# A change to a kernel

A Trainium2 kernel in Tile for eight cores. Each change is traced through the code before it is run; then its result is given, and at the end why.

## The inputs

From the reference program:

~~~python
kernel_name = 'mk_vit_tower_postln_d1_tok_img1024_r4_1ee1a2'
~~~

The reference program's inputs, by name, type and shape, before any split over the cores:

~~~text
x: bfloat16 [64, 3, 96, 96]
L0_tok_W: bfloat16 [256, 768]
L0_tok_b: bfloat16 [256]
L0_tok_cls_token: bfloat16 [1, 1, 256]
L0_tok_pos_enc: bfloat16 [1, 37, 256]
L0_attn_W_in: bfloat16 [1024, 256]
L0_attn_conv_w: bfloat16 [512, 1, 4]
L0_attn_conv_b: bfloat16 [512]
L0_attn_W_x: bfloat16 [33, 512]
L0_attn_W_dt: bfloat16 [512, 1]
L0_attn_b_dt: bfloat16 [512]
L0_attn_A_log: bfloat16 [512, 16]
L0_attn_D_param: bfloat16 [512]
L0_attn_W_out: bfloat16 [256, 512]
L0_ffn_gate_w: bfloat16 [32, 256]
L0_ffn_expert_gate: bfloat16 [32, 128, 256]
L0_ffn_expert_up: bfloat16 [32, 128, 256]
L0_ffn_expert_down: bfloat16 [32, 256, 128]
L0_ffn_shared_gate_w: bfloat16 [128, 256]
L0_ffn_shared_up_w: bfloat16 [128, 256]
L0_ffn_shared_down_w: bfloat16 [256, 128]
~~~

## The kernel

This version passes the check below.

~~~python
import concourse.bass as bass
import concourse.tile as tile
from concourse import mybir
F32 = mybir.dt.float32
F32R = mybir.dt.float32r
BF = mybir.dt.bfloat16
AF = mybir.ActivationFunctionType
OP = mybir.AluOpType
AX = mybir.AxisListType
NB, T = 8, 37
NT = NB * T
D, DI, S = 256, 512, 16
E, I = 32, 128
GROUPS = [(0, 4), (4, 8)]
NG = 4 * T
UNITS = [(0, 3), (3, 3), (6, 2), (8, 3), (11, 3), (14, 2)]
def input_shard_spec():
    return {"x": (("core_a", "core_b", "hbm"), None, None, None)}
def kernel(tc, ins, outs):
    nc = tc.nc
    ins = {k: v[tuple(slice(None) for _ in v.shape)] for k, v in ins.items()}
    out = outs[0][:, :, :]
    P = 128
    ctx = []
    def pool(**kw):
        cm = tc.tile_pool(**kw)
        p = cm.__enter__()
        ctx.append(cm)
        return p
    cst = pool(name="cst", bufs=1)
    drp = pool(name="drp", bufs=1, space=bass.MemoryType.DRAM)
    ps = pool(name="ps", bufs=2, space=bass.MemoryType.PSUM)
    psd = pool(name="psd", bufs=3, space=bass.MemoryType.PSUM)
    psy = pool(name="psy", bufs=2, space=bass.MemoryType.PSUM)
    psa = pool(name="psa", bufs=1, space=bass.MemoryType.PSUM)
    dap = pool(name="dap", bufs=1)
    fs = pool(name="fs", bufs=1)
    frc = tc.tile_pool(name="fr", bufs=1)
    fr = frc.__enter__()
    tags = {id(ps): "mm", id(psd): "dbu", id(psy): "y", id(psa): "acc"}
    rot = {"cyc": [ps, psd, psy, psd, ps, psd, psy, psa], "i": 0}
    def psum(shape, dt=F32, p=None):
        if p is None:
            p = rot["cyc"][rot["i"] % len(rot["cyc"])]
            rot["i"] += 1
        full = [128, 512] if dt == F32 else [128, 1024]
        tag = tags[id(p)]
        t = p.tile(full, dt, tag=tag, name=tag)
        n = 1
        for k in shape[1:]:
            n *= k
        v = t[0:shape[0], 0:n]
        if len(shape) == 3:
            v = v.rearrange("p (a b) -> p a b", b=shape[2])
        elif len(shape) == 4:
            v = v.rearrange("p (a b c) -> p a b c", b=shape[2], c=shape[3])
        return v
    mm = nc.tensor.matmul
    man = tc.manual_schedule()
    man.__enter__()
    x = ins["x"]
    idf = cst.tile([P, P], F32, name="idf")
    nc.vector.memset(idf[:], 0.0)
    nc.gpsimd.affine_select(out=idf[:], in_=idf[:], compare_op=OP.not_equal, fill=1.0, base=0,
                            pattern=[[-1, P]], channel_multiplier=1)
    xs = fr.tile([96, 3, 8, 96], BF, name="xs")
    for c in range(3):
        nc.sync.dma_start(out=xs[:, c].rearrange("p i w -> p (i w)"),
                          in_=x[:, c].rearrange("b (r i) w -> b r (i w)", i=8))
    cvr = fr.tile([P, 4, 4], BF, name="cvr")
    alog = fr.tile([P, 4, 16], BF, name="alog")
    wxs = fr.tile([33, 512], BF, name="wxs")
    sm = [fr.tile([P, 4], BF, name="sm%d" % j) for j in range(4)]
    def vec(n):
        a = ins[n]
        return a.rearrange("(k p) o -> p (k o)", p=P) if len(a.shape) == 2 else a.rearrange("(k p) -> p k", p=P)
    posb = fr.tile([97, 256], BF, name="posb")
    nc.vector.memset(posb[:], 0.0)
    with nc.allow_non_contiguous_dma("small per-channel vectors"):
        nc.scalar.dma_start(out=alog[:], in_=ins["L0_attn_A_log"].rearrange("(k p) s -> p k s", p=P))
        nc.gpsimd.dma_start(out=cvr[:], in_=ins["L0_attn_conv_w"].rearrange("(k p) o c -> p k (o c)", p=P))
        nc.gpsimd.dma_start(out=posb[0:37, :], in_=ins["L0_tok_pos_enc"][0])
        nc.gpsimd.dma_start(out=posb[64:65, :], in_=ins["L0_tok_b"].unsqueeze(0))
        nc.gpsimd.dma_start(out=posb[96:97, :], in_=ins["L0_tok_cls_token"][0])
        nc.gpsimd.dma_start(out=wxs[:], in_=ins["L0_attn_W_x"][:, :])
        nc.gpsimd.dma_start(out=sm[0][:], in_=vec("L0_attn_conv_b"))
        nc.gpsimd.dma_start(out=sm[1][:], in_=vec("L0_attn_W_dt"))
        nc.gpsimd.dma_start(out=sm[2][:], in_=vec("L0_attn_b_dt"))
        nc.gpsimd.dma_start(out=sm[3][:], in_=vec("L0_attn_D_param"))
    tokWT = fr.tile([P, 6, 256], BF, name="tokWT")
    winT = fr.tile([P, 2, 1024], BF, name="winT")
    woT = cst.tile([P, 4, 256], BF, name="woT")
    gwT = cst.tile([P, 2, 32], BF, name="gwT")
    nc.sync.dma_start_transpose(out=tokWT[:], in_=ins["L0_tok_W"][:, :])
    nc.sync.dma_start_transpose(out=winT[:], in_=ins["L0_attn_W_in"][:, :])
    nc.sync.dma_start_transpose(out=woT[:], in_=ins["L0_attn_W_out"][:, :])
    nc.sync.dma_start_transpose(out=gwT[:], in_=ins["L0_ffn_gate_w"][:, :])
    wgT = cst.tile([P, 2, 33, 128], BF, name="wgT")
    wuT = cst.tile([P, 2, 33, 128], BF, name="wuT")
    wdT = cst.tile([P, 33, 256], BF, name="wdT")
    EC = 4
    wjobs = []
    for e0 in range(0, E, EC):
        for w, n in ((wgT, "L0_ffn_expert_gate"), (wuT, "L0_ffn_expert_up")):
            wjobs.append((w[:, :, e0:e0 + EC, :].rearrange("p k e i -> p k (e i)"),
                          ins[n][e0:e0 + EC].rearrange("e i d -> (e i) d")))
        wjobs.append((wdT[:, e0:e0 + EC, :].rearrange("p e d -> p (e d)").unsqueeze(1),
                      ins["L0_ffn_expert_down"][e0:e0 + EC].rearrange("e d i -> (e d) i")))
    wjobs.append((wgT[:, :, 32, :], ins["L0_ffn_shared_gate_w"][:, :]))
    wjobs.append((wuT[:, :, 32, :], ins["L0_ffn_shared_up_w"][:, :]))
    wjobs.append((wdT[:, 32:33, :], ins["L0_ffn_shared_down_w"][:, :]))
    def wload(k):
        for _ in range(k):
            o_, i_ = wjobs.pop(0)
            nc.sync.dma_start_transpose(out=o_, in_=i_)
    wload(8)
    nhalf = cst.tile([P, 2], F32, name="nhalf")
    nc.gpsimd.memset(nhalf[:], -0.5)
    zb = fr.tile([P, 512], BF, name="zb")
    nc.vector.memset(zb[:], 0.0)
    pwm = psum([P, 512], F32, psa)
    def warm(n, cols=512):
        for _ in range(n):
            mm(pwm[:, 0:cols], lhsT=zb[:, 0:P], rhs=zb[:, 0:cols], start=True, stop=True, skip_group_check=True)
    warm(7)
    idb = cst.tile([P, P], BF, name="idb")
    nc.vector.tensor_copy(idb[:], idf[:])
    xdh = fr.tile([P, 2, 8, 40], BF, name="xdh")
    xdl = fr.tile([P, 2, 8, 40], BF, name="xdl")
    for t_ in (xdh, xdl):
        nc.vector.memset(t_[:].rearrange("p a b t -> p (a b) t")[:, :, 0:3], 0.0)
    oh = fr.tile([97, 8, 37], BF, name="oh")
    nc.vector.memset(oh[:], 0.0)
    nc.vector.tensor_copy(oh[0:37], idb[0:37, 0:37].unsqueeze(1).to_broadcast([37, 8, 37]))
    nc.vector.memset(oh[64:65, :, 1:37], 1.0)
    nc.vector.memset(oh[96:97, :, 0:1], 1.0)
    wxBC = fr.tile([P, 4, P], BF, name="wxBC")
    nc.vector.memset(wxBC[:], 0.0)
    A = cst.tile([P, 4, 16], F32, name="A")
    nc.scalar.activation(A[:], alog[:], AF.Exp)
    dmy = fr.tile([P, 2], F32, name="dmy")
    dA0 = [dap.tile([P, 1, 8, NG], F32, tag="dS", name="dS", bufs=2) for _ in range(2)]
    dAJ = {(dt, hf): dap.tile([P, 2, 8, NG], F32, tag="dJ", name="dJ", bufs=4) for dt in (1, 2) for hf in range(2)}
    for t_ in dA0 + list(dAJ.values()):
        nc.gpsimd.memset(t_[:].rearrange("p g s n -> p (g s n)").rearrange("p (x t) -> p x t", t=T)[:, :, 0:1], 0.0)
    maskT = fs.tile([111, 37, 16], BF, name="maskT")
    nc.gpsimd.memset(maskT[:], 0.0)
    for k in range(3):
        nc.gpsimd.affine_select(out=maskT[:], in_=maskT[:], compare_op=OP.not_equal, fill=1.0, base=-37 * k,
                                pattern=[[-1, 37], [0, 16]], channel_multiplier=1)
    xT = fr.tile([P, 6, 48, 6], BF, name="xT")
    xr = fr.tile([96, 3, 6, 8, 16], BF, name="xr")
    cv = fr.tile([P, 4, 4], F32, name="cv")
    dconv = fr.tile([P, 8, P], BF, name="dconv")
    for c in range(3):
        nc.vector.tensor_copy(xr[:, c], xs[:, c].rearrange("p i (n j) -> p n i j", j=16))
    nc.vector.tensor_copy(cv[:], cvr[:])
    for c in range(3):
        pt = psum([P, 6, 96], BF)
        for nw in range(6):
            nc.tensor.transpose(pt[:, nw, :], xr[:, c, nw].rearrange("p i j -> p (i j)"), idb[0:96, 0:96])
        src = pt.rearrange("p n (m q) -> p q m n", q=2)
        nc.scalar.copy(xT[:, 2 * c], src[:, 0])
        nc.vector.tensor_copy(xT[:, 2 * c + 1], src[:, 1])
    nc.scalar.activation(dmy[:], idf[:, 0:2], AF.Silu)
    h0h = cst.tile([P, 2, NT], BF, name="h0h")
    h0l = cst.tile([P, 2, NT], BF, name="h0l")
    for k in range(0, 8):
        nc.vector.tensor_scalar(dconv[:, k, :], idb[:], cv[:, k // 4, k % 4:k % 4 + 1], None, op0=OP.mult)
    for m in range(2):
        ph = psum([P, 8, 37])
        mm(ph, lhsT=posb[:, m * 128:(m + 1) * 128], rhs=oh[:], start=True, stop=False)
        for f in range(6):
            mm(ph[:, :, 1:37], lhsT=tokWT[:, f, m * 128:(m + 1) * 128],
               rhs=xT[:, f].rearrange("p (b h) w -> p b (h w)", b=8), start=False, stop=(f == 5))
        phf = ph.rearrange("p b t -> p (b t)")
        nc.scalar.copy(h0h[:, m], phf)
        nc.vector.tensor_tensor(h0l[:, m], phf, h0h[:, m], op=OP.subtract)
    warm(2)
    def inproj(ms, pools=(None,) * 4):
        pf = [psum([P, 8, 37], F32, pools[i]) for i in range(len(ms))]
        for i_, hh in enumerate((h0h, h0l)):
            for k in range(2):
                for p_, m in zip(pf, ms):
                    mm(p_.rearrange("p b t -> p (b t)"), lhsT=winT[:, k, m * 128:(m + 1) * 128], rhs=hh[:, k],
                       start=(i_ == 0 and k == 0), stop=(i_ == 1 and k == 1))
        return pf
    u = fs.tile([P, 4, NT], F32, name="u")
    uh = cst.tile([P, 4, NT], BF, name="uh")
    ul = cst.tile([P, 4, NT], BF, name="ul")
    smf = cst.tile([P, 4, 4], F32, name="smf")
    pwx = psum([P, 4, 34], BF)
    for k in range(4):
        nc.tensor.transpose(pwx[:, k, 0:33], wxs[:, k * 128:(k + 1) * 128], idb[0:33, 0:33])
    wxT = fr.tile([P, 4, P], BF, name="wxT")
    nc.vector.tensor_copy(wxT[:], pwx[:, :, 0:1].to_broadcast([P, 4, P]))
    nc.vector.tensor_copy(wxBC[:, :, 0:16], pwx[:, :, 1:17])
    nc.vector.tensor_copy(wxBC[:, :, 32:48], pwx[:, :, 17:33])
    p0_, p3_ = inproj([0, 3])
    p1_, p2_ = inproj([1, 2])
    xc = fr.tile([P, 2, 8, 37], F32, name="xc")
    tp = fr.tile([P, 3, 8, 37], F32, name="tp")
    def split(dt, p_):
        nc.scalar.copy(xdh[:, dt, :, 3:40], p_)
        nc.vector.tensor_tensor(xdl[:, dt, :, 3:40], p_, xdh[:, dt, :, 3:40], op=OP.subtract)
    def tap3(k):
        if k == 3:
            nc.vector.tensor_scalar(xc[:, 1], p3_, cv[:, 3, 3:4], None, op0=OP.mult)
        else:
            o_ = xc[:, 1, :, 3 - k:37]
            nc.vector.scalar_tensor_tensor(o_, p3_[:, :, 0:34 + k], cv[:, 3, k:k + 1], o_, op0=OP.mult, op1=OP.add)
    def tap2(k):
        o_ = xc[:, 0] if k == 3 else tp[:, k, :, 3 - k:37]
        nc.scalar.activation(o_, p2_[:, :, 0:34 + k], AF.Copy, scale=cv[:, 2, k:k + 1])
        if k < 3:
            nc.gpsimd.tensor_tensor(xc[:, 0, :, 3 - k:37], xc[:, 0, :, 3 - k:37], o_, op=OP.add)
    split(0, p0_)
    tap3(3)
    tap3(2)
    split(1, p1_)
    tap3(1)
    tap3(0)
    for j in range(4):
        nc.gpsimd.tensor_copy(smf[:, :, j], sm[j][:])
    nc.gpsimd.tensor_scalar(A[:], A[:], -1.0, None, op0=OP.mult)
    pBC = psum([P, NT], F32, psa)
    pdt = psum([P, NT], F32, psy)
    def usplit(dt, src):
        nc.scalar.activation(u[:, dt], src.rearrange("p b t -> p (b t)"), AF.Silu, bias=smf[:, dt, 0:1])
        nc.vector.tensor_copy(uh[:, dt], u[:, dt])
        nc.vector.tensor_tensor(ul[:, dt], u[:, dt], uh[:, dt], op=OP.subtract)
    def conv(dt):
        pc = psum([P, 8, 37], F32, (psd, ps)[dt % 2])
        n = 0
        for xx in (xdh, xdl):
            for k in range(4):
                mm(pc, lhsT=dconv[:, dt * 4 + k, :], rhs=xx[:, dt, :, k:k + 37], start=(n == 0), stop=(n == 7))
                n += 1
        return pc
    def xproj(k, first=False, last=False):
        for i_, uu in enumerate((uh, ul)):
            mm(pBC, lhsT=wxBC[:, k], rhs=uu[:, k], start=(first and i_ == 0), stop=(last and i_ == 1))
            mm(pdt, lhsT=wxT[:, k], rhs=uu[:, k], start=(first and i_ == 0), stop=(last and i_ == 1))
    tap2(3)
    tap2(2)
    pc0 = conv(0)
    pc1 = conv(1)
    usplit(0, pc0)
    tap2(1)
    tap2(0)
    usplit(3, xc[:, 1])
    usplit(1, pc1)
    usplit(2, xc[:, 0])
    xproj(0, True)
    xproj(3)
    xproj(1)
    xproj(2, False, True)
    pzs = inproj([4, 5], (ps, ps))
    nc.scalar.activation(dmy[:], idf[:, 0:2], AF.Softplus)
    delta = cst.tile([P, 4, NT], F32, name="delta")
    CS = fr.tile([48, NT], F32, name="CS")
    BS = fr.tile([16, 8, 3, 37], BF, name="BS")
    pB = pBC[0:16, :].rearrange("p (b t) -> p b t", b=8)
    nc.vector.tensor_copy(BS[:, :, 0, :], pB)
    nc.vector.tensor_tensor(BS[:, :, 2, :], pB, BS[:, :, 0, :], op=OP.subtract)
    nc.vector.tensor_copy(BS[:, :, 1, :], BS[:, :, 0, :])
    nc.scalar.activation(delta[:, 0], pdt, AF.Softplus, bias=smf[:, 0, 2:3], scale=smf[:, 0, 1:2])
    nc.scalar.copy(CS[32:48, :], pBC[32:48, :])
    cdr = drp.tile([16, NT], F32, name="cdr")
    nc.sync.dma_start(out=cdr[:, :], in_=CS[32:48, :])
    Cb = cst.tile([P, 16, NT], F32, name="Cb")
    for s0, s1 in ((0, 2), (2, 6), (6, 11), (11, 16)):
        nc.sync.dma_start(out=Cb[:, s0:s1].rearrange("p s n -> p (s n)"),
                          in_=cdr[s0:s1, :].rearrange("s n -> (s n)").partition_broadcast(P))
    wload(len(wjobs))
    for dt in range(1, 4):
        nc.scalar.activation(delta[:, dt], pdt, AF.Softplus, bias=smf[:, dt, 2:3], scale=smf[:, dt, 1:2])
    pzs += inproj([6], (psy,))
    pBT = psum([111, 8, 16], BF, psd)
    for b in range(8):
        nc.tensor.transpose(pBT[:, b, :], BS[:, b].rearrange("p k t -> p (k t)"), idb[0:16, 0:16])
    pzs += inproj([7], (psa,))
    BT = fs.tile([111, 8, 16], BF, name="BT")
    bd = cst.tile([111, 8, 37, 16], BF, name="bd")
    def mkbd(eng, b):
        eng.tensor_tensor(bd[:, b], maskT[:], BT[:, b].unsqueeze(1).to_broadcast([111, 37, 16]), op=OP.mult)
    duSs = {}
    duT = cst.tile([111, 4, 8, P], BF, name="duT")
    def du_split(dt, e1, e2, e3):
        du = fs.tile([P, NT], F32, tag="du", name="du", bufs=1)
        d3 = du[:].rearrange("p (b t) -> p b t", b=8)
        duS = duSs[dt] = fs.tile([P, 8, 3, 37], BF, tag="duS", name="duS", bufs=1)
        e1.tensor_tensor(du[:], delta[:, dt], u[:, dt], op=OP.mult)
        e1.tensor_copy(duS[:, :, 0, :], d3)
        e2.tensor_tensor(duS[:, :, 1, :], d3, duS[:, :, 0, :], op=OP.subtract)
        e3.tensor_copy(duS[:, :, 2, :], duS[:, :, 0, :])
    pduT = {}
    def du_tr(dt, p=None):
        pT = pduT[dt] = psum([111, 8, 128], BF, p)
        for b in range(8):
            nc.tensor.transpose(pT[:, b, :], duSs[dt][:, b].rearrange("p k t -> p (k t)"), idb[:])
    def du_cp(dt):
        if dt < 2:
            nc.vector.tensor_copy(duT[:, dt], pduT[dt])
        else:
            nc.scalar.copy(duT[:, dt], pduT[dt])
    dD = cst.tile([P, 4, P], BF, name="dD")
    for dt in range(4):
        nc.gpsimd.tensor_scalar(dD[:, dt, :], idb[:], smf[:, dt, 3:4], None, op0=OP.mult)
    du_split(0, nc.vector, nc.vector, nc.vector)
    nc.vector.tensor_copy(BT[:], pBT)
    mkbd(nc.gpsimd, 3)
    mkbd(nc.vector, 0)
    du_tr(0, psd)
    mkbd(nc.vector, 1)
    du_cp(0)
    mkbd(nc.vector, 2)
    rot["cyc"] = [ps]
    def expg(dt, hf, g=None):
        d4 = delta[:, dt].rearrange("p (g b t) -> p g b t", g=2, t=T)[:, :, :, 1:37]
        t_ = dA0[hf] if dt == 0 else dAJ[dt, hf]
        v = t_[:].rearrange("p g s (b t) -> p g s b t", t=T)
        for s in range(8):
            sc_ = A[:, dt, hf * 8 + s:hf * 8 + s + 1]
            if g is not None:
                nc.scalar.activation(v[:, 0 if dt == 0 else g, s, :, 1:37], d4[:, g], AF.Exp, scale=sc_)
            else:
                nc.scalar.activation(v[:, :, s, :, 1:37], d4, AF.Exp, scale=sc_)
    def dAv(g, dt, s0, ns):
        hf, so = divmod(s0, 8)
        t_ = dA0[hf][:, 0] if dt == 0 else dAJ[dt, hf][:, g]
        return t_[:, so:so + ns].rearrange("p s n -> p (s n)")
    sz = cst.tile([P, 4, NT], F32, name="sz")
    for hf in range(2):
        expg(0, hf, 0)
        for dt in (2 * hf, 2 * hf + 1):
            nc.scalar.activation(sz[:, dt], pzs[dt].rearrange("p b t -> p (b t)"), AF.Tanh, scale=0.5)
    expg(1, 0)
    expg(1, 1)
    yzs = {}
    for g, (b0, b1) in enumerate(GROUPS):
        n = (b1 - b0) * T
        yzs[g] = (cst.tile([P, 4, n], BF, name="yh%d" % g), cst.tile([P, 4, n], BF, name="yl%d" % g))
    units = []
    for g, (b0, b1) in enumerate(GROUPS):
        units += [(g, dt, s0, ns) for dt in range(4) for s0, ns in UNITS]
    N0 = sum(1 for u_ in units if u_[0] == 0)
    N = len(units)
    def scan_all(hooks):
        pds, hcs, pys, pend, late = {}, {}, {}, [], []
        def dbu(i):
            g, dt, s0, ns = units[i]
            b0, b1 = GROUPS[g]
            nb = b1 - b0
            pd = psum([P, ns, nb, T], F32, psd)
            for b in range(nb):
                mm(pd[:, :, b, :], lhsT=duT[:, dt, b0 + b], rhs=bd[:, b0 + b, :, s0:s0 + ns].rearrange("p t s -> p s t"),
                   start=True, stop=True)
            pds[i] = pd
        def fold(eng, i):
            hc, k = hcs[i]
            eng.tensor_tensor(hc[:, 0], hc[:, 0], hc[:, k - 1], op=OP.add)
            hcs[i] = (hc, k - 1)
        def ysum(i, i_now):
            g, dt, s0, ns = units[i]
            b0, b1 = GROUPS[g]
            n = (b1 - b0) * T
            if s0 == 0:
                py = pys[g, dt] = pys[g, dt] if (g, dt) in pys else psum([P, n], F32, psy)
                for i_, uu in enumerate((uh, ul)):
                    mm(py, lhsT=dD[:, dt], rhs=uu[:, dt, b0 * T:b1 * T], start=(i_ == 0), stop=False)
            py = pys[g, dt]
            hc, k = hcs.pop(i)
            last = s0 + ns == S
            for s in range(k):
                mm(py, lhsT=idf[:], rhs=hc[:, s], start=False, stop=(last and s == k - 1))
            if last:
                def fin_():
                    yh, yl = yzs[g]
                    yz = wk.tile([P, n], F32, tag="yz", name="yz", bufs=1)
                    nc.vector.scalar_tensor_tensor(yz[:], py, 0.5, sz[:, dt, b0 * T:b1 * T], op0=OP.mult, op1=OP.mult)
                    if g == 0 or dt == 3:
                        nc.vector.tensor_copy(yh[:, dt], yz[:])
                        nc.vector.tensor_tensor(yl[:, dt], yz[:], yh[:, dt], op=OP.subtract)
                    else:
                        nc.scalar.copy(yh[:, dt], yz[:])
                        late.append(lambda: nc.vector.tensor_tensor(yl[:, dt], yz[:], yh[:, dt], op=OP.subtract))
                pend.append((i_now + (2 if i_now < N - 1 else 0), fin_))
        LAG = 3
        dbu(0)
        dbu(1)
        dbu(2)
        py = psum([P, 512], F32, psy)
        for _ in range(12):
            mm(py, lhsT=idb[:], rhs=h0h[:].rearrange("p a n -> p (a n)")[:, 0:512], start=True, stop=True,
               skip_group_check=True)
        pys[0, 0] = py[:, 0:NG]
        for i in range(N + LAG + 2):
            if 0 < i < N - 2:
                dbu(i + 2)
            if i < N:
                g, dt, s0, ns = units[i]
                b0, b1 = GROUPS[g]
                n = (b1 - b0) * T
                h = wk.tile([P, 444], F32, tag="h", name="h", bufs=3)
                nc.vector.tensor_tensor_scan(
                    h[:, 0:ns * n], dAv(g, dt, s0, ns),
                    pds.pop(i).rearrange("p s b t -> p (s b t)"), 0.0, op0=OP.mult, op1=OP.add)
                if i >= 16 and i % 8 >= 4:
                    r = i % 4
                    hcf = (u, delta)[r // 2][:].rearrange("p a n -> p (a n)")[:, (r % 2) * 444:(r % 2) * 444 + 444]
                else:
                    hcf = wk.tile([P, 444], F32, tag="hc", name="hc", bufs=4)
                hc = hcf[:, 0:ns * n].rearrange("p (s n) -> p s n", n=n)
                (nc.vector if i in (N - 3, N - 1) else nc.gpsimd).tensor_tensor(hc, h[:, 0:ns * n].rearrange("p (s n) -> p s n", n=n),
                                        Cb[:, s0:s0 + ns, b0 * T:b1 * T], op=OP.mult)
                hcs[i] = (hc, ns)
                if g == 1 and s0 in (3, 6, 14) and i < N - 3:
                    fold(nc.gpsimd, i)
            while late:
                late.pop(0)()
            while pend and pend[0][0] <= i:
                pend.pop(0)[1]()
            if 0 <= i - LAG < N:
                ysum(i - LAG, i)
            for f in hooks.get(i, ()):
                f()
            yield
    frc.__exit__(None, None, None)
    dap2 = pool(name="dap2", bufs=1, reuse_waits="tile")
    wk = pool(name="wk", bufs=2, reuse_waits="tile")
    for hf in range(2):
        dAJ[3, hf] = t_ = dap2.tile([P, 2, 8, NG], F32, tag="dJ", name="dJ", bufs=2)
        nc.gpsimd.memset(t_[:].rearrange("p g s n -> p (g s n)").rearrange("p (x t) -> p x t", t=T)[:, :, 0:1], 0.0)
    def mksz(dt):
        nc.vector.scalar_tensor_tensor(sz[:, dt], sz[:, dt], 1.0, pzs[dt].rearrange("p b t -> p (b t)"),
                                       op0=OP.add, op1=OP.mult)
    def step(gen, k=1):
        for _ in range(k):
            if next(gen, "end") == "end":
                return False
        return True
    V, G = nc.vector, nc.gpsimd
    hooks = {
        0: [lambda: du_split(1, V, V, V)],
        1: [lambda: mksz(0), lambda: mksz(1)],
        2: [lambda: du_tr(1, ps)],
        3: [lambda: du_cp(1), lambda: mksz(2), lambda: mksz(3)],
        6: [lambda: du_split(2, V, V, V)],
        5: [lambda: mkbd(G, 4)],
        8: [lambda: du_tr(2, ps), lambda: du_cp(2), lambda: expg(2, 0), lambda: expg(2, 1), lambda: mkbd(G, 5)],
        11: [lambda: du_split(3, V, V, V)],
        13: [lambda: du_tr(3, ps), lambda: du_cp(3), lambda: expg(3, 0, 0), lambda: expg(3, 1, 0),
             lambda: expg(0, 0, 1), lambda: expg(0, 1, 1), lambda: expg(3, 0, 1), lambda: expg(3, 1, 1)],
        16: [lambda: mkbd(V, 6), lambda: step(p0)],
        19: [lambda: mkbd(V, 7)],
        23: [lambda: step(p0)],
        47: [lambda: step(p1)],
        48: [lambda: step(p1)],
    }
    st, hbl, hbl2, accs, ogs = {}, {}, {}, {}, {}
    def post(g, prot):
        b0, b1 = GROUPS[g]
        n = (b1 - b0) * T
        npair = (b1 - b0) // 2
        yh, yl = yzs[g]
        save = None
        h1 = wk.tile([P, npair, 256], F32, tag="h1", name="h1", bufs=1)[0:74]
        hb = wk.tile([P, 2, n], BF, tag="hb%d" % g, name="hb", bufs=1)
        hl = wk.tile([P, 2, n], BF, tag="hl%d" % g, name="hl", bufs=1)
        hbl[g] = (hb, hl)
        mv = wk.tile([74, npair, 2], F32, tag="mv", name="mv", bufs=1)
        rs = wk.tile([74, npair], F32, tag="rs", name="rs", bufs=1)
        pA, pB_ = prot
        po2 = psum([74, npair, 256], F32, pA)
        pos = [po2[:, pr] for pr in range(npair)]
        def W(pr, ks):
            c0 = b0 * T + pr * 74
            po = pos[pr]
            if 0 in ks:
                for k in range(2):
                    for hh in (h0h, h0l):
                        mm(po[:, k * 128:(k + 1) * 128], lhsT=hh[:, k, c0:c0 + 74], rhs=idb[:],
                           start=(pr != 1 and k == 0 and hh is h0h), stop=False, skip_group_check=True)
            for k in ks:
                for yy in (yh, yl):
                    mm(po, lhsT=yy[:, k, pr * 74:(pr + 1) * 74], rhs=woT[:, k], start=False,
                       stop=(k == 3 and yy is yl), skip_group_check=True)
        for pr in range(npair):
            W(pr, (0, 1))
        yield
        for pr in range(npair):
            W(pr, (2,))
        yield
        for pr in range(npair):
            W(pr, (3,))
        pts = psum([P, npair, 2, 74], F32, pB_)
        yield
        for pr in range(npair):
            bs = wk.tile([74, 6], F32, tag="bs", name="bs")
            nc.vector.bn_stats(bs[:], pos[pr])
            nc.vector.bn_aggr(mv[:, pr], bs[:])
        nc.vector.tensor_scalar(mv[:, :, 1], mv[:, :, 1], 1e-5, None, op0=OP.add)
        nc.vector.tensor_scalar(mv[:, :, 0], mv[:, :, 0], -1.0, None, op0=OP.mult)
        yield
        nc.gpsimd.tensor_tensor(rs[:], mv[:, :, 1], nhalf[0:74, 0:1].to_broadcast([74, npair]), op=OP.pow)
        nc.gpsimd.tensor_tensor(mv[:, :, 0], mv[:, :, 0], rs[:], op=OP.mult)
        yield
        for pr in range(npair):
            nc.scalar.activation(h1[:, pr], pos[pr], AF.Identity, bias=mv[:, pr, 0:1], scale=rs[:, pr:pr + 1])
        yield
        if g == 0:
            yield
        for pr in range(npair):
            for k in range(2):
                nc.tensor.transpose(pts[:, pr, k, :], h1[:, pr, k * 128:(k + 1) * 128], idf[0:74, 0:74])
        yield
        hv = [t_[:].rearrange("p k (r t) -> p r k t", r=npair) for t_ in (hb, hl)]
        nc.scalar.copy(hv[0], pts)
        if g == 0:
            yield
        nc.vector.tensor_tensor(hv[1], pts, hv[0], op=OP.subtract)
        hbl2[g] = True
        yield
        if g == 0:
            yield
        pl = psum([74, npair, 32], F32, pB_)
        for pr in range(npair):
            sl = slice(pr * 74, (pr + 1) * 74)
            for k in range(2):
                for i_, hh in enumerate((hb, hl)):
                    mm(pl[:, pr], lhsT=hh[:, k, sl], rhs=gwT[:, k], start=(k == 0 and i_ == 0), stop=(k == 1 and i_ == 1))
        yield
        lg = wk.tile([74, npair, 32], F32, tag="lg", name="lg", bufs=1)
        sc = wk.tile([74, npair, 32], F32, tag="sc", name="sc", bufs=1)
        nc.vector.tensor_scalar(lg[:], pl, 1e-30, None, op0=OP.add)
        nc.scalar.activation(sc[:], lg[:], AF.Silu)
        rl = wk.tile([74, npair, 32], F32, tag="rl", name="rl", bufs=1)
        nc.vector.reciprocal(rl[:], lg[:])
        yield
        nc.vector.tensor_tensor(sc[:], sc[:], rl[:], op=OP.mult)
        gs = wk.tile([74, npair, 8], F32, tag="gs", name="gs", bufs=1)
        nc.vector.tensor_reduce(gs[:], sc[:].rearrange("p r (g e) -> p r g e", e=4), axis=AX.X, op=OP.add)
        g8 = wk.tile([74, npair, 8], F32, tag="g8", name="g8", bufs=1)
        gm = wk.tile([74, npair, 8], F32, tag="gm", name="gm", bufs=1)
        for pr in range(npair):
            nc.vector.max(g8[:, pr], gs[:, pr])
        yield
        nc.vector.tensor_tensor(gm[:], gs[:], g8[:, :, 3:4].to_broadcast([74, npair, 8]), op=OP.is_ge)
        ms = wk.tile([74, npair, 32], F32, tag="ms", name="ms", bufs=1)
        nc.vector.tensor_tensor(ms[:].rearrange("p r (g e) -> p r g e", e=4), sc[:].rearrange("p r (g e) -> p r g e", e=4),
                                gm[:].unsqueeze(3).to_broadcast([74, npair, 8, 4]), op=OP.mult)
        t8 = wk.tile([74, npair, 8], F32, tag="t8", name="t8", bufs=1)
        rp = wk.tile([74, npair, 32], F32, tag="rl", name="rp", bufs=1)
        for pr in range(npair):
            nc.vector.max(t8[:, pr], ms[:, pr])
        yield
        sw = wk.tile([74, npair], F32, tag="sw", name="sw", bufs=1)
        nc.vector.tensor_reduce(sw[:], t8[:], axis=AX.X, op=OP.add)
        for pr in range(npair):
            nc.vector.match_replace(rp[:, pr], t8[:, pr], ms[:, pr], 0.0)
        nc.vector.tensor_scalar(sw[:], sw[:], 1e-12, None, op0=OP.max)
        nc.vector.tensor_tensor(ms[:], ms[:], rp[:], op=OP.subtract)
        nc.vector.reciprocal(sw[:], sw[:])
        yield
        cb = wk.tile([74, npair, 32], BF, tag="cb", name="cb", bufs=1)
        nc.vector.tensor_tensor(cb[:], ms[:], sw[:].unsqueeze(2).to_broadcast([74, npair, 32]), op=OP.mult)
        if g == 0:
            yield
        pcT = psum([32, npair, 74], BF, pB_)
        for pr in range(npair):
            nc.tensor.transpose(pcT[:, pr, :], cb[:, pr], idb[0:74, 0:74])
        yield
        cT = wk.tile([32, n], BF, tag="cT", name="cT", bufs=1)
        nc.vector.tensor_copy(cT[:], pcT.rearrange("p r t -> p (r t)"))
        cdw = drp.tile([32, n], BF, name="cdw%d" % g)
        nc.sync.dma_start(out=cdw[:, :], in_=cT[:])
        wbt = dap.tile([P, 32, n], BF, tag="dJ", name="wbt%d" % g, bufs=4)
        for e0 in range(0, 32, 8):
            nc.sync.dma_start(
                out=wbt[:, e0:e0 + 8].rearrange("p e n -> p (e n)"),
                in_=cdw[e0:e0 + 8, :].rearrange("e n -> (e n)").partition_broadcast(P))
        st[g] = (hb, hl, wbt)
        yield
    def moe_units(g, lead):
        b0, b1 = GROUPS[g]
        n = (b1 - b0) * T
        step = 512 // n
        hb, hl = hbl[g]
        def nextp():
            c_ = mcyc["pools"]
            mcyc["i"] += 1
            return c_[mcyc["i"] % len(c_)]
        order = [32] + list(range(32))
        units = [order[i:i + step] for i in range(0, 33, step)]
        hus = {}
        def gu(i):
            es = units[i]
            ne = len(es)
            pg = psum([P, ne, n], F32, nextp())
            pu = psum([P, ne, n], F32, nextp())
            for w, pp in ((wgT, pg), (wuT, pu)):
                for i_, e in enumerate(es):
                    for k in range(2):
                        mm(pp[:, i_], lhsT=w[:, k, e], rhs=hb[:, k], start=(k == 0), stop=(k == 1))
            sg = wk.tile([P, step, n], BF, tag="sg", name="sg", bufs=2)
            nc.scalar.activation(sg[:, 0:ne], pg, AF.Silu)
            if i < 10:
                if i == 0:
                    hus["t"] = dap.tile([P, 10, step, n], BF, tag="dJ", name="hu%d" % g, bufs=4)
                hu = hus["t"][:, i]
            else:
                hu = wk.tile([P, step, n], BF, tag="hu", name="hu", bufs=1)[:]
            if g == 0 and i < 3:
                nc.scalar.copy(hu[:, 0:ne], pu)
                pu = hu[:, 0:ne]
            yield
            nc.vector.tensor_tensor(hu[:, 0:ne], pu, sg[:, 0:ne], op=OP.mult)
            hus[i] = hu
        def down(i):
            es = units[i]
            ne = len(es)
            hu = hus.pop(i)
            wbt = st[g][2]
            o = 1 if es[0] == 32 else 0
            nc.vector.tensor_tensor(hu[:, o:ne], hu[:, o:ne], wbt[:, es[o]:es[o] + ne - o], op=OP.mult)
            yield
            for i_, e in enumerate(es):
                for m in range(2):
                    mm(hus["acc"][:, m], lhsT=wdT[:, e, m * 128:(m + 1) * 128], rhs=hu[:, i_], start=False,
                       stop=(i == len(units) - 1), skip_group_check=True)
        nu = len(units)
        d = [down(i) for i in range(nu)]
        nd = {"wb": 0, "mm": 0}
        def more(kind):
            if nd[kind] < nu:
                if kind == "wb" and nd[kind] == 0:
                    accinit()
                next(d[nd[kind]], None)
                nd[kind] += 1
        def accinit():
            t_ = hus["acc"] = psum([P, 2, n], F32, psa)
            for m in range(2):
                mm(t_[:, m], lhsT=idb[:], rhs=hb[:, m], start=(m == 0), stop=False, skip_group_check=True)
                mm(t_[:, m], lhsT=idb[:], rhs=hl[:, m], start=False, stop=False, skip_group_check=True)
        pg_ = None
        for i in range(nu):
            g_ = gu(i)
            next(g_)
            if i >= lead:
                more("wb")
            yield
            if pg_ is not None:
                next(pg_, None)
            pg_ = g_
            if i > lead:
                more("mm")
            yield
        next(pg_, None)
        gd[g] = True
        more("wb")
        more("wb")
        while nd["mm"] < nu:
            more("wb")
            more("mm")
            yield
        accs[g] = hus["acc"]
    def final(g):
        b0, b1 = GROUPS[g]
        n = (b1 - b0) * T
        npair = (b1 - b0) // 2
        acc = accs[g]
        ao = wk.tile([P, 2, 256], F32, tag="h1", name="ao", bufs=1)[:, :, 0:n]
        sp = g == 1
        for pr in range(npair if sp else 1):
            sl = slice(pr * 74, (pr + 1) * 74) if sp else slice(0, n)
            nc.scalar.copy(ao[:, :, sl], acc[:, :, sl])
        yield
        og = wk.tile([74, npair, 256], BF, tag="og%d" % g, name="og", bufs=1)
        mv = wk.tile([74, npair, 2], F32, tag="mv2", name="mv", bufs=1)
        rs = wk.tile([74, npair], F32, tag="rs2", name="rs2", bufs=1)
        if sp:
            pt = [psum([74, 256], F32, psy) for pr in range(npair)]
        else:
            pt2 = psum([74, npair, 256], F32, psy)
            pt = [pt2[:, pr] for pr in range(npair)]
        for pr in range(npair):
            for k in range(2):
                nc.tensor.transpose(pt[pr][:, k * 128:(k + 1) * 128], ao[:, k, pr * 74:(pr + 1) * 74], idf[:])
        yield
        for pr in range(npair):
            bs = wk.tile([74, 6], F32, tag="bs", name="bs")
            nc.vector.bn_stats(bs[:], pt[pr])
            nc.vector.bn_aggr(mv[:, pr], bs[:])
            nc.vector.tensor_scalar(mv[:, pr, 1:2], mv[:, pr, 1:2], 1e-5, None, op0=OP.add)
            if sp:
                nc.gpsimd.tensor_tensor(rs[:, pr:pr + 1], mv[:, pr, 1:2], nhalf[0:74, 0:1], op=OP.pow)
        yield
        if not sp:
            nc.gpsimd.tensor_tensor(rs[:], mv[:, :, 1], nhalf[0:74, 0:1].to_broadcast([74, npair]), op=OP.pow)
        yield
        yield
        for pr in range(npair):
            nc.vector.tensor_scalar(og[:, pr], pt[pr], mv[:, pr, 0:1], rs[:, pr:pr + 1], op0=OP.subtract, op1=OP.mult)
            yield
        ogs[g] = og
    mcyc = {"pools": [ps], "i": 0}
    gd = {}
    p0, p1 = post(0, (psa, ps)), post(1, (psy, psy))
    m0, m1 = moe_units(0, 7), moe_units(1, 11)
    n0 = 0
    for i, _ in enumerate(scan_all(hooks)):
        if i >= N0 + 4:
            step(p0)
        if i < N - 3 and 0 in hbl2 and n0 < 10:
            step(m0)
            n0 += 1
    mcyc["pools"] = [ps, psd, psd, ps, psd]
    f0, n1 = final(0), 0
    ov = out.rearrange("(r b2 bb) t d -> b2 (bb t) r d", r=8, bb=2)
    ev = [dap2.tile([74, 2, 8, 256], BF, tag="dJ", name="ev%d" % i, bufs=2) for i in range(2)]
    with tc.collective(replica_groups=[list(range(8))], shared_outs=[e[:] for e in ev], sems=4) as cc:
        incs = []
        def send(g):
            for pr in range(2):
                incs.append(cc.remote_dma_broadcast_einops(ev[g][:, pr], ogs[g][:, pr], remote_sem=cc.sems[len(incs)],
                                                           repeat="R p f -> S p R f"))
        while step(p1):
            if 1 not in hbl2:
                step(m0, 2)
            else:
                step(m0)
                if n1 < 22 and 0 in gd:
                    step(m1, 2)
                    n1 += 2
        while 0 not in accs:
            step(m0)
        while step(f0):
            step(m1, 2)
        send(0)
        while step(m1):
            pass
        for _ in final(1):
            pass
        send(1)
        for i in range(4):
            cc.wait_inc(cc.sems[i], incs[i], acquire=[ev[i // 2][:, i % 2]])
            (nc.sync, nc.scalar)[i % 2].dma_start(out=ov[i], in_=ev[i // 2][:, i % 2])
    man.__exit__(None, None, None)
    for cm in reversed(ctx):
        cm.__exit__(None, None, None)
~~~

## The check

Each version is built for the chip and then run in the instruction-level simulator with its race detector on. The run must end, and the outputs must be finite and agree with the reference within bounds. A version can fail by a data race, a semaphore race, a deadlock, NaN or inf, wrong values, a read of memory that it has not written, or a refusal by the build. The simulator fills memory that was never written with NaN and refuses most reads of bytes that still belong to an earlier tile. Tile gives a tile its slot at its first write; tiles of one tag take their slots in the order in which the code first writes them, while other ready work may be reordered; a deadlock over slots is found when the kernel is built.

## Change 1, to the kernel above

~~~diff
--- before.py
+++ after.py
@@ -245,8 +245,8 @@
     tap2(2)
     pc0 = conv(0)
     pc1 = conv(1)
+    tap2(1)
     usplit(0, pc0)
-    tap2(1)
     tap2(0)
     usplit(3, xc[:, 1])
     usplit(1, pc1)
@@ -265,7 +265,7 @@
     nc.vector.tensor_tensor(BS[:, :, 2, :], pB, BS[:, :, 0, :], op=OP.subtract)
     nc.vector.tensor_copy(BS[:, :, 1, :], BS[:, :, 0, :])
     nc.scalar.activation(delta[:, 0], pdt, AF.Softplus, bias=smf[:, 0, 2:3], scale=smf[:, 0, 1:2])
-    nc.scalar.copy(CS[32:48, :], pBC[32:48, :])
+    nc.gpsimd.tensor_copy(CS[32:48, :], pBC[32:48, :])
     cdr = drp.tile([16, NT], F32, name="cdr")
     nc.sync.dma_start(out=cdr[:, :], in_=CS[32:48, :])
     Cb = cst.tile([P, 16, NT], F32, name="Cb")
@@ -286,35 +286,46 @@
         eng.tensor_tensor(bd[:, b], maskT[:], BT[:, b].unsqueeze(1).to_broadcast([111, 37, 16]), op=OP.mult)
     duSs = {}
     duT = cst.tile([111, 4, 8, P], BF, name="duT")
-    def du_split(dt, e1, e2, e3):
-        du = fs.tile([P, NT], F32, tag="du", name="du", bufs=1)
-        d3 = du[:].rearrange("p (b t) -> p b t", b=8)
-        duS = duSs[dt] = fs.tile([P, 8, 3, 37], BF, tag="duS", name="duS", bufs=1)
-        e1.tensor_tensor(du[:], delta[:, dt], u[:, dt], op=OP.mult)
-        e1.tensor_copy(duS[:, :, 0, :], d3)
-        e2.tensor_tensor(duS[:, :, 1, :], d3, duS[:, :, 0, :], op=OP.subtract)
-        e3.tensor_copy(duS[:, :, 2, :], duS[:, :, 0, :])
+    dus = {}
+    def du_split(dt, e1, e2, e3, b0=0, b1=8):
+        if dt not in dus:
+            dus[dt] = (fs.tile([P, NT], F32, tag="du", name="du", bufs=1),
+                       fs.tile([P, 8, 3, 37], BF, tag="duS", name="duS", bufs=1))
+        du, duS = dus[dt]
+        duSs[dt] = duS
+        d3 = du[:].rearrange("p (b t) -> p b t", b=8)[:, b0:b1]
+        c = slice(b0 * T, b1 * T)
+        e1.tensor_tensor(du[:, c], delta[:, dt, c], u[:, dt, c], op=OP.mult)
+        e1.tensor_copy(duS[:, b0:b1, 0, :], d3)
+        e2.tensor_tensor(duS[:, b0:b1, 1, :], d3, duS[:, b0:b1, 0, :], op=OP.subtract)
+        e3.tensor_copy(duS[:, b0:b1, 2, :], duS[:, b0:b1, 0, :])
     pduT = {}
-    def du_tr(dt, p=None):
-        pT = pduT[dt] = psum([111, 8, 128], BF, p)
-        for b in range(8):
+    def du_tr(dt, p=None, b0=0, b1=8):
+        if dt not in pduT:
+            pduT[dt] = psum([111, 8, 128], BF, p)
+        pT = pduT[dt]
+        for b in range(b0, b1):
             nc.tensor.transpose(pT[:, b, :], duSs[dt][:, b].rearrange("p k t -> p (k t)"), idb[:])
-    def du_cp(dt):
+    def du_cp(dt, b0=0, b1=8):
         if dt < 2:
-            nc.vector.tensor_copy(duT[:, dt], pduT[dt])
+            nc.vector.tensor_copy(duT[:, dt, b0:b1], pduT[dt][:, b0:b1])
         else:
             nc.scalar.copy(duT[:, dt], pduT[dt])
     dD = cst.tile([P, 4, P], BF, name="dD")
-    for dt in range(4):
+    def mkdD(dt):
         nc.gpsimd.tensor_scalar(dD[:, dt, :], idb[:], smf[:, dt, 3:4], None, op0=OP.mult)
-    du_split(0, nc.vector, nc.vector, nc.vector)
+    mkdD(0)
+    mkdD(1)
+    du_split(0, nc.vector, nc.vector, nc.vector, 0, 4)
     nc.vector.tensor_copy(BT[:], pBT)
     mkbd(nc.gpsimd, 3)
     mkbd(nc.vector, 0)
-    du_tr(0, psd)
+    du_tr(0, psd, 0, 4)
+    du_cp(0, 0, 4)
     mkbd(nc.vector, 1)
-    du_cp(0)
     mkbd(nc.vector, 2)
+    mkdD(2)
+    mkdD(3)
     rot["cyc"] = [ps]
     def expg(dt, hf, g=None):
         d4 = delta[:, dt].rearrange("p (g b t) -> p g b t", g=2, t=T)[:, :, :, 1:37]
@@ -389,6 +400,9 @@
         LAG = 3
         dbu(0)
         dbu(1)
+        du_split(0, nc.vector, nc.vector, nc.vector, 4, 8)
+        du_tr(0, psd, 4, 8)
+        du_cp(0, 4, 8)
         dbu(2)
         py = psum([P, 512], F32, psy)
         for _ in range(12):
~~~

### Trace

1. The hunks in order, without judgement.
 - Hunk 1: `tap2(1)` moves ahead of `usplit(0, pc0)`. It touches `tp[:, 1]`, `xc[:, 0]` and the Scalar and GpSimd queues.
 - Hunk 2: the copy of `pBC[32:48, :]` into `CS[32:48, :]` moves from `nc.scalar.copy` to `nc.gpsimd.tensor_copy`. `pBC` comes from `psum([P, NT], F32, psa)`.
 - Hunk 3: `du_split`, `du_tr` and `du_cp` gain a batch range `b0:b1`. `dus` caches the tiles of tags `du` and `duS` (bufs=1) per `dt`. `dD` is split into `mkdD`. The calls for dt 0 now cover batches 0 to 3, and `du_cp(0, 0, 4)` precedes `mkbd(nc.vector, 1)`.
 - Hunk 4: batches 4 to 7 of dt 0 are split, transposed and copied inside `scan_all`, between `dbu(1)` and `dbu(2)`.

2. Hunk 1. `tap2(k)` issues `nc.scalar.activation(o_, p2_[:, :, 0:34 + k], AF.Copy, scale=cv[:, 2, k:k + 1])` and then a GpSimd add into `xc[:, 0, :, 3 - k:37]`.
 For k=1, `o_` is `tp[:, 1, :, 2:37]`, 35 columns, and the source is `p2_[:, :, 0:35]`, also 35.
 Does `usplit(0, pc0)` share anything with it? It reads `pc0` and `smf`, and writes `u[:, 0]`, `uh[:, 0]` and `ul[:, 0]`. None of these is `tp`, `xc[:, 0]` or `p2_`.
 The adds into `xc[:, 0]` keep the order 3, 2, 1, 0, and `usplit(2, xc[:, 0])` still follows. `cv` is written long before. This hunk closes.

3. Hunk 2, the operand's memory. `psa = pool(name="psa", bufs=1, space=bass.MemoryType.PSUM)` and `pBC = psum([P, NT], F32, psa)`, so `pBC` is a view of a PSUM tile. The new line is `nc.gpsimd.tensor_copy(CS[32:48, :], pBC[32:48, :])`: engine GpSimd, source in PSUM, destination `CS` in SBUF from `fr`.
 Is that operand legal for GpSimd? The Trainium skill, in its page on PSUM, states that GpSimd can neither read nor write PSUM, and that a GpSimd operation with a PSUM operand fails the back end's verifier.
 Could the engine be re-picked? The line names `nc.gpsimd`, not `nc.any`, so no engine selection applies to it.
 Could the slice have been copied to SBUF earlier? `pBC` is only bound at `psum(...)`, and the matmuls of `xproj` write it directly with `mm(pBC, lhsT=wxBC[:, k], ...)`. It is PSUM at that line.
 Does any other GpSimd line take a PSUM source? `tap2` runs its GpSimd add on `xc` and `o_`, both SBUF, while the Scalar engine reads `p2_`. `mkbd(nc.gpsimd, 3)` reads `maskT` and `BT`, both SBUF. `nc.gpsimd.tensor_copy(smf[:, :, j], sm[j][:])` is SBUF to SBUF. In `scan_all` the GpSimd product reads `h` and `Cb`. The new line is alone in this, and it executes unconditionally in straight-line code.
 Finding: an operand that the hardware rules do not allow, met while the kernel is built.

4. Hunk 3, first trip. `du_split(0, V, V, V, 0, 4)`: `dt not in dus`, so both tiles are made. `c = slice(0, 148)`, and `d3` is `du` viewed `[P, 8, 37]` and cut to batches 0 to 3. `du[:, 0:148]` takes `delta[:, 0, 0:148]` times `u[:, 0, 0:148]`. The three thirds of `duS[:, 0:4]` follow in order. Shapes are `[128, 4, 37]` on both sides.
 `du_tr(0, psd, 0, 4)` allocates one `[111, 8, 128]` BF view of a `psd` slot: 8 * 128 * 2 = 2048 bytes, one bank. It transposes batches 0 to 3, each reading `duS[:, b]` as 3 * 37 = 111 columns. All were written.
 `du_cp(0, 0, 4)` reads `pduT[0][:, 0:4]`, exactly the written part, into `duT[:, 0, 0:4]`.

5. Hunk 3, later trips. `du_split(1, V, V, V)` from hook 0 uses b0=0, b1=8, so `c = slice(0, 296)`, the whole of NT = 296. `du_tr(1, ps)` and `du_cp(1)` use full ranges, and the scalar branch for dt 2 and 3 is unchanged.
 Tags `du` and `duS` have bufs=1: dt 1's first write waits for dt 0's last reader. Dt 0's second half is issued in `scan_all` before the loop, thus before hook 0. The writing order is kept.

6. Hunk 4, the slots of `psd` (bufs=3, tag `dbu`). `pBT` takes a slot, is read by `nc.vector.tensor_copy(BT[:], pBT)` and is then done. `pduT[0]` takes one at its first transpose and now stays live until `du_cp(0, 4, 8)`. `dbu(0)` and `dbu(1)` take two more, first written after it. Live together: `pduT[0]`, pd0 and pd1, which is three.
 Does `dbu(2)` find a slot? It needs the release of `pduT[0]`, whose last read `du_cp(0, 4, 8)` is on the Vector queue. That copy waits only for the second transposes, which wait on the second `du_split`, none of which waits for a scan. So no cycle closes here. The earlier conv and inproj slots in `psd` have readers issued earlier.

7. Do `dbu(0)` and `dbu(1)` need batches 4 to 7? Units 0 and 1 are g=0, b0=0, b1=4, so they read `duT[:, 0, 0:4]` and `bd[:, 0:4]`. `mkbd(nc.gpsimd, 3)` with `mkbd(nc.vector, 0)`, `1` and `2` fills these. Batches 4 to 7 of dt 0 are first needed at unit 24 (g=1, dt=0), after `du_cp(0, 4, 8)`.
 The second half reads `delta[:, 0, 148:296]` and `u[:, 0, 148:296]`. The reuse of `u` and `delta` as `hcf` begins at i >= 16, later than this read.
 The second transposes carry on in the same bank after a Vector read of its first half. The transposes do not accumulate, and the tile dependencies order accesses to one bank.

8. `mkdD`: all four dts are made before `scan_all`, with `mkdD(2)` and `mkdD(3)` following the `mkbd` calls. `ysum` first reads `dD[:, 0]` at i = 3. The operands `idb` and `smf` are SBUF. This closes.

9. Weighing. The splitting of dt 0 is consistent in ranges, slots and order, and hunk 1 is harmless. The fault of step 3 is certain on every schedule and is met before any simulated instruction: a GpSimd copy with a PSUM source. The forecast is a refusal of the kernel by the build on that operand.

Verdict before the run: the build refuses it (chance of passing: 3 in 100).

### Result

The version was refused by the build.

~~~text
ValueError: I-409 (InstTensorCopy): ins[0], tensor 'acc_336', is in PSUM, which the Pool engine (nc.gpsimd) cannot read or write, and the compiler refuses it. Issue this instruction on nc.vector or nc.scalar, or give it a tensor in SBUF
~~~

## Trying a fix

Step 3 found this. The message's `ins[0]` is `pBC[32:48, :]`; `acc_336` carries the tag `acc` of pool `psa`, and the InstTensorCopy on Pool is the line into `CS[32:48, :]`. The copy needs an engine that reads PSUM; Vector supplies that and still leaves the Scalar queue, as the change wanted.

~~~diff
--- before.py
+++ after.py
@@ -266,5 +266,5 @@
     nc.vector.tensor_copy(BS[:, :, 1, :], BS[:, :, 0, :])
     nc.scalar.activation(delta[:, 0], pdt, AF.Softplus, bias=smf[:, 0, 2:3], scale=smf[:, 0, 1:2])
-    nc.gpsimd.tensor_copy(CS[32:48, :], pBC[32:48, :])
+    nc.vector.tensor_copy(CS[32:48, :], pBC[32:48, :])
     cdr = drp.tile([16, NT], F32, name="cdr")
     nc.sync.dma_start(out=cdr[:, :], in_=CS[32:48, :])
~~~

Vector reads PSUM, and no other GpSimd line takes a PSUM source. The copy follows the three `BS` operations on the Vector queue and waits only for `pBC`, so no cycle forms before `inproj([7], (psa,))` takes the slot. What the refusal may have hidden is the split of dt 0: `pduT[0]`, pd0 and pd1 fill the three `psd` slots, but `du_cp(0, 4, 8)` precedes `dbu(2)` and every scan. A pass is likely. Chance of passing: 88 in 100.

The patched version passed the check.

The pass confirms that the `pBC` copy was what the build refused, and that the version with all hunks together builds and runs clean in the simulator; it was not run on a chip. The patch cures the fault: the copy now runs on an engine that may read PSUM. It gives up only the choice of GpSimd and puts one more copy on the Vector queue. No run tested the moved `tap2(1)` or the split of dt 0 alone.

## Why change 1 failed

The rule that decides is that the Pool engine can neither read nor write PSUM; the message states it, and so does the Trainium skill's PSUM page. Before the change the line was `nc.scalar.copy(CS[32:48, :], pBC[32:48, :])`. The Scalar engine may read PSUM, and that engine name was all that protected the line.

On a chip. The build refuses this version, so no program exists and nothing reaches a chip.

The trace in hindsight. The forecast was right, and by the right cause. Step 3 decided it and holds: it followed `pBC` to `psa` and saw that `nc.gpsimd` is named outright.

Step 2 is loose on one point: for k=3 `tap2` writes `xc[:, 0]` with the Scalar activation and issues no GpSimd add, so only k=2, 1 and 0 add, in that order. The counts recompute: 35 columns for k=1, a slice of 148 for four batches, 2048 bytes for the transposed tile, three live slots of `psd`, and unit 24 as the first of g=1.

The refusal itself settles nothing about hunks 1, 3 and 4. The patched version changes only the engine of the `pBC` copy, so the splitting of dt 0 and the moved `tap2(1)` stand in it, and its pass bears out for the simulator, for all of them together, what steps 2 and 4 to 8 expected. Step 7's ordering of bank accesses between Vector and TensorE rests on Tile's tracking.

To carry over. When a change moves a copy to another engine by name, trace each operand back to the pool that made it; a view from a PSUM pool can be given to the Vector or Scalar engine as the source of a copy, never to `nc.gpsimd`.
